# A change to a kernel

A Trainium2 kernel in raw Bass. Each change is traced through the code before it is run; then its result is given, and at the end why.

## The inputs

From the reference program:

~~~python
kernel_name = 'mk_metaformer_d1_conv_nhwc128_2ec4f1'
~~~

The reference program's inputs, by name, type and shape:

~~~text
x: float32 [4, 32, 128, 128]
L0_conv_key_w: float32 [1, 16, 16, 9, 2]
L0_conv_key_skip_w: float32 [1, 16]
L0_conv_key_skip_b: float32 [16]
L0_conv_query_w: float32 [1, 16, 16, 9, 2]
L0_conv_query_skip_w: float32 [1, 16]
L0_conv_query_skip_b: float32 [16]
L0_conv_value_w: float32 [1, 16, 16, 9, 2]
L0_conv_value_skip_w: float32 [1, 16]
L0_conv_value_skip_b: float32 [16]
L0_conv_proj_w: float32 [16, 1, 32, 17, 2]
L0_conv_proj_skip_w: float32 [16, 1]
L0_conv_proj_skip_b: float32 [1]
L0_conv_norm1_g: float32 [1]
L0_conv_norm1_b: float32 [1]
L0_conv_attn_norm_g: float32 [1]
L0_conv_attn_norm_b: float32 [1]
L0_conv_norm2_g: float32 [1]
L0_conv_norm2_b: float32 [1]
L0_conv_mixer_w1: float32 [1, 1, 32, 17, 2]
L0_conv_mixer_skip_w1: float32 [1, 1]
L0_conv_mixer_skip_b1: float32 [1]
L0_conv_mixer_norm_g1: float32 [1]
L0_conv_mixer_norm_b1: float32 [1]
L0_conv_mixer_w2: float32 [1, 1, 32, 17, 2]
L0_conv_mixer_skip_w2: float32 [1, 1]
L0_conv_mixer_skip_b2: float32 [1]
L0_conv_mixer_norm_g2: float32 [1]
L0_conv_mixer_norm_b2: float32 [1]
L0_conv_mixer_out_g: float32 [1]
L0_conv_mixer_out_b: float32 [1]
L0_ffn_W: float32 [128, 128]
L0_ffn_V: float32 [128, 128]
L0_ffn_gamma: float32 [128]
L0_ffn_beta: float32 [128]
~~~

## The kernel

This version passes the check below. Parts that the changes do not touch are left out, as marked.

~~~python
from contextlib import ExitStack
import numpy as np
import concourse.bass as bass
from concourse import mybir
F32 = mybir.dt.float32
I32 = mybir.dt.int32
ALU = mybir.AluOpType
ACT = mybir.ActivationFunctionType
AX = mybir.AxisListType
NT, H, W = 128, 128, 128
NB, TB = 4, 32
NH, HG = 16, 4
MH, MW = 32, 16
MODES = MW * 2 * MH
LH, LW = 16, 8
NF = 65
PIX = H * W
LN_C_EPS, EPS = 1e-6, 1e-5
XC = 8
XR = H // XC
LN_POOL = [4, 8] + 6 * [12]
G4 = NT // 4
# ... lines 23 to 27 left out
LN_POOL_N = [sum(LN_POOL[:c]) // 4 for c in range(XC + 1)]
LN_ACT_N = [4 * c - LN_POOL_N[c] for c in range(XC + 1)]
LAG_P2, LAG_M2 = 5, 7
MIX_RING = 5
WR_AFTER = [0, 0, 0, 0, 5, 10, 13, 16]
XN_OUT = 4 * ["xn_0_3"] + 2 * ["xn_4_5"] + 2 * ["xn_6_7"]
MIX_ACT = 4
XA_AFTER = {3: (0,), 11: (1,), 15: (2,), 23: (3,), 27: (4,), 31: (5, 6, 7)}
LAG_TR, LAG_MV, LAG_W, LAG_WX, LAG_SQ = 6, 7, 8, 9, 10
STEPS, BURN = 16, 8
G0_EARLY, WARM = 11, 4
BM_ACT, LEAD = 2, 6
ROOTS_1 = XC + 6
GUESS = 0.5
Q = H // STEPS
CHUNKS = TB * Q
GR = NB
TOL = 1e-5
FUNCS = [("c", 0), ("c", 32)] + [("c", k) for k in range(1, 32)] + [("s", k) for k in range(1, 33)]
ROWS = ([("c", k) for k in range(33)] + [("s", k) for k in range(1, 33)]
        + [("c", k) for k in range(33, 65)] + [("s", k) for k in range(33, 64)])
SCALARS = ["norm1_g", "attn_norm_g", "attn_norm_b", "norm2_g", "norm2_b", "mixer_norm_g1",
           "mixer_norm_b1", "mixer_norm_g2", "mixer_out_g", "mixer_out_b", "mixer_skip_w1",
           "mixer_skip_b1", "mixer_skip_w2"]
ROW_AT = {n: (i, 1) for i, n in enumerate(SCALARS)}
for _i, _n in enumerate(["query_skip_w", "key_skip_w", "value_skip_w", "proj_skip_w"]):
    ROW_AT[_n] = (len(SCALARS) + NH * _i, NH)
ROW_W = len(SCALARS) + 4 * NH
ROW_AT["mixer_w1"] = (ROW_W, MH * 17 * 2)
ROW_AT["mixer_w2"] = (ROW_W + MH * 17 * 2, MH * 17 * 2)
ROW_N = ROW_W + 2 * MH * 17 * 2
def constants():
    n = np.arange(128)
    def func(f, k):
        a = 2 * np.pi * n * k / 128
        return np.cos(a) if f == "c" else np.sin(a)
    half = np.array([2 ** -0.5 if f == "c" and k in (0, 32) else 1 for f, k in FUNCS])
# ... lines 65 to 100 left out
CONST, CONST_AT = constants()
def metaformer(nc, t, out):
# ... lines 103 to 106 left out
    with ctx:
        def sb(name, shape, dt=F32):
            return ctx.enter_context(nc.sbuf_tensor(name, shape, dt))
        def sem(name):
            return ctx.enter_context(nc.semaphore(name))
        PS = ctx.enter_context(nc.psum_tensor("PS", [128, 8, 512], F32))
        CST = sb("CST", [128, CONST.shape[1]])
        def const(name):
            a, n = CONST_AT[name]
            return CST[:, a:a + n]
# ... lines 117 to 119 left out
        def const_on(name, n):
            a = CONST_AT[name][0]
            return CST[:, a:a + n]
# ... lines 123 to 127 left out
        SML = sb("SML", [128, 2624])
        FLAG = sb("FLAG", [1, 1], I32)
        def flat(a):
            n = 1
            for k in a.shape:
                n *= k
            names = "abcde"[:len(a.shape)]
            v = a.rearrange(" ".join(names) + " -> (" + " ".join(names) + ")") if len(names) > 1 else a
            return v.unsqueeze(0)
# ... lines 137 to 168 left out
        PRM = BIG3[:, 12544:12544 + ROW_N]
# ... lines 170 to 186 left out
        PROD_AT = [(BIG2, 6144 + 1536 * k) for k in range(6)] + [(BIG3, 10336), (BIG3, 2144)]
        def prod(n):
            tile, a = PROD_AT[n % 8]
            return tile[:, a:a + 1536].rearrange("p (w k h) -> p w k h", k=3, h=MH)
# ... lines 191 to 198 left out
        x1m = BIG3[:, 4352:5440].rearrange("t (h v w) -> t h v w", v=2, w=17)
        z2 = BIG3[:, 5440:6528].rearrange("t (h v w) -> t h v w", v=2, w=17)
        z2q = BIG3[:, 0:1024]
        z2g = BIG3[:, 1024:1056]
        z2t = BIG3[:, 6528:7616].rearrange("t (h v w) -> t h v w", v=2, w=17)
        ta2 = BIG3[:, 12288:16384].rearrange("k (g n) -> k g n", n=H)
        st2 = BIG3[:, 10240:10240 + NT * 6].rearrange("h (t k) -> h t k", k=6)
        row_scale = BIG1[:, :].rearrange("d (c h t) -> d c h t", c=XC, t=XR)
        def w_bank(g):
            return 2 + g % 2 if g < G4 - 4 else 8 - G4 + g
        def scale_of(g):
            return row_scale[:, g // 4, :, 4 * (g % 4):4 * (g % 4) + 4]
        wx_step = BIG3[:, :].rearrange("d (b q j t) -> d b q j t", b=NB, q=Q, t=TB)
        def wx(g):
            v = BIG3[:, :].rearrange("d (b h t) -> d b h t", b=NB, t=TB)
            return v[:, 4 * g // TB, :, 4 * g % TB:4 * g % TB + 4]
# ... lines 215 to 223 left out
        v_t = SML[:, 1408:1536]
# ... lines 225 to 236 left out
        def s(name):
            if name not in scn:
                scn[name] = len(scn)
                assert len(scn) <= 54
            return sc[:, scn[name]:scn[name] + 1]
        def prm(name):
            a, n = ROW_AT[name]
            return PRM[:, a:a + n]
        def modes(a):
            return a.rearrange("t (w v h) -> t w v h", v=2, h=MH)
        z3_1 = BIG3[:, 4096:5632].rearrange("t (w k h) -> t w k h", k=3, h=MH)
        z3_2 = BIG3[:, 9216:10752].rearrange("t (w k h) -> t w k h", k=3, h=MH)
        wy_rows = nc.dram_tensor("wy_rows", [NH, 3 * MW * MH], F32).ap()
        rs_rows = nc.dram_tensor("rs_rows", [XC, H, XR], F32).ap()
        xn_tok = nc.dram_tensor("xn_rows", [NT, H, W], F32).ap()
        xn_row = xn_tok.rearrange("t h w -> h t w")
        sems = {}
        def S(name):
            if name not in sems:
                sems[name] = sem(name)
            return sems[name]
        def bank(k):
            return PS[:, k, :]
        cx_ps = PS[:, 0:2, :].rearrange("t a n -> t (a n)")
        y_ps = PS[:, 2:4, :].rearrange("t a n -> t (a n)")
        modes_ps = PS[:, 4:6, :].rearrange("t a n -> t (a n)")
        P2_N = [min(P2_T, NT - P2_T * g) for g in range((NT + P2_T - 1) // P2_T)]
        X1_AT = {k: ((k - 1) // 7, 68 * ((k - 1) % 7)) for k in range(1, 16)} | {0: (2, 68), 16: (2, 102)}
        def four(x, n):
            u, j = n // 2, n % 2
            return x[:, 8 * u:8 * u + 8, :].rearrange("h (a j t) w -> h a j (t w)", a=2, j=2)[:, :, j, :]
        def four_at(n):
            t = 8 * (n // 2) + 2 * (n % 2)
            return [t, t + 1, t + 4, t + 5]
        def columns(g):
            return x_t[:, :, 4 * g:4 * g + 4].rearrange("t h w -> t w h")
        def halves(k):
            return bank(k).rearrange("h (a x) -> h a x", a=2)
        def emptied(e, name, n):
            if (n + 1) // 2:
                e.wait_ge(S(name + "_act"), (n + 1) // 2)
            if n // 2:
                e.wait_ge(S(name + "_dve"), n // 2)
        def empty(e, name, n0, n1, move):
            act = e is scalar_engine
            for n in range(n0, n1):
                if (n % 2 == 0) == act:
                    e.wait_ge(S(name + "_filled"), n + 1)
                    move(e, n).then_inc(S(name + ("_act" if act else "_dve")), 1)
        def copy(e, o, i):
            return e.activation(o, i, ACT.Copy) if e is scalar_engine else e.tensor_copy(o, i)
        def move_rs(e, n):
            b, t = P1_T * P1_AT[n] // TB, P1_T * P1_AT[n] % TB
            return copy(e, rs[:, b, :, t:t + P1_T], PS[:, n % 4, :].rearrange("w (t f) -> w f t", t=P1_T))
        def mode_parts():
            v = PS[:, 4:6, :].rearrange("t a (k s v w) -> t s w v (a k)", k=8, s=2, v=2)
            yield slice(0, 16), v[:, 0]
            yield slice(31, 16, -1), v[:, 1, :, :, 1:16]
            yield slice(16, 17), v[:, 1, :, :, 0:1]
        def move_rx(e, n):
            return copy(e, rx[:, 4 * n:4 * n + 4, :].rearrange("f j t -> f (j t)"), bank(n % 4))
        def move_zt(base):
            return lambda e, n: copy(e, zt[:, :, 4 * n:4 * n + 4],
                                     PS[0:64, base + n % 4, :].rearrange("k (p t) -> k t p", p=4))
        def move_ta(ta, base):
            return lambda e, n: copy(e, ta[:, 4 * n:4 * n + 4, :].rearrange("k g n -> k (g n)"),
                                     bank(base + n % 4))
        def move_p2(e, n):
            k = P2_N[n]
            return copy(e, p2[:, :, P2_T * n:P2_T * n + k],
                        PS[:, 6 + n % 2, 0:33 * k].rearrange("w (t f) -> w f t", f=33))
        def move_lnw(e, n):
            return copy(e, ln_w[:, n % 2].rearrange("w (h t) -> w h t", t=4),
                        bank(n % 2).rearrange("w (t h) -> w h t", t=4))
        def at(states, g, j):
            return states[:, :, bass.ds(j, 1), TB * g:TB * g + TB]
        def start_kept(g):
            a, b = TB * g, TB * g + TB
            last = y_s[:, :, STEPS - 1, a:b]
            yield start_a[:, 1:Q, a:b], last[:, 0:Q - 1, :]
            yield start_a[:, 0, a + 1:b], last[:, Q - 1, 0:TB - 1]
        def sums(g, dj):
            return PS[:, g + GR * dj, 0:Q * TB].rearrange("d (q j t) -> d q j t", q=Q, t=TB)
        def unrolled(n, turn):
            for i in range(1, n):
                turn(i)
        def recur(e, sweep, results=None, judge=None):
            def looped(n, turn):
                with e.Fori(1, n) as i:
                    turn(i)
# ... lines 327 to 398 left out
            def results(turn):
                for g in range(G4):
                    sp.wait_ge(S("result"), turn * G4 + g + 1)
                    sp.dma_start(out_row[:, 4 * g:4 * g + 4, :],
                                 a0[:, 4 * g:4 * g + 4, :]).then_inc(S("stored"), 16)
# ... lines 404 to 413 left out
            def link(ins):
                seq[0] += 1
                ins.then_inc(S("pool_seq"), 1)
                pool.wait_ge(S("pool_seq"), seq[0])
# ... lines 418 to 422 left out
            def lows(v):
                return v.rearrange("n w (q h) -> n w q h", h=8)[:, :, 0::3, :]
            def a(part):
                return w_val[:, :, 1:9, part].rearrange("n (k h) w -> n w k h", k=2)
            def b(part):
                return lows(w_proj[:, :, 1:1 + LW, part].rearrange("n h w -> n w h"))
# ... lines 429 to 497 left out
        def _(pe):
            def mm(o, l, rhs, start=True, stop=True, **k):
                return pe.matmul(o, l, rhs, start=start, stop=stop, **k)
            def tr(o, i):
                n = i.partition_size() if callable(i.partition_size) else i.partition_size
                return pe.matmul(o, i, ident[0:n, 0:n], is_transpose=True, start=True, stop=True)
            def gram(b, q0, q1):
                for q in range(q0, q1):
                    v = rs[:, b, 4 * q:4 * q + 4, :].rearrange("w f t -> w (f t)")
                    last = mm(PS[:, 7, 128 * b:128 * b + 128], v, v, q == 0, q == 31)
                if q1 == 32:
                    last.then_inc(S("gram"), 1)
# ... lines 510 to 554 left out
            def low_gram(j0, j1):
                for j in range(j0, j1):
                    f = rx[0:64 if j == 0 else 128, j, :]
                    mm(PS[:, 0, 0:128], f, f, j == 0, False)
# ... lines 559 to 577 left out
            def attend(hg, ks=(0, 1)):
                for k in ks:
                    pe.wait_ge(S("prod"), 2 * HG * hg + HG * (k + 1))
                    for a in range(2):
                        for b in range(NB):
                            tb = slice(TB * b, TB * b + TB)
                            v = prod(4 * hg + b)[:, 8 * k:8 * k + 8]
                            rhs = v[:, :, 0::2, :] if a else v[:, :, 1:2, :].to_broadcast([128, 8, 2, MH])
                            last = mm(PS[tb, 2 + k, :], prob_t[:, hg, tb], rhs, hg == 0 and a == 0,
                                      hg == 3 and a == 1, skip_group_check=True)
                return last
# ... lines 589 to 615 left out
                last = mm(PS[tb, 6, 0:32], fold, gx[:, tb])
            last.then_inc(S("gf_filled"), 1)
            attend(3, [1])
            mm(PS[0:1, 7, 0:1], ones[0:1, 0:1], ones[0:1, 0:1]).then_inc(S("y_filled"), 1)
            pe.wait_ge(S("gf"), 1)
            mm(PS[:, 6, 256:384], cft, gf).then_inc(S("k1_filled"), 1)
            pe.wait_ge(S("dg"), 1)
            mm(PS[:, 6, 384:512], ones, dg).then_inc(S("bc_filled"), 1)
            def transposes(i, z3, n, zb):
                if n % 4 == 0:
                    pe.wait_ge(S(f"z3_{i}"), n // 4 + 1)
                for p in range(4 * n, 4 * n + 4):
                    part, w = p // 16, p % 16
                    last = tr(PS[0:64, zb + n % 4, 128 * (p % 4):128 * (p % 4) + 128], z3[:, w, 1 - part:3 - part, :])
                last.then_inc(S(f"zt{i}_filled"), 1)
            def rows(i, ta, tb):
                for n in range(8):
                    if n >= 4:
                        emptied(pe, f"ta{i}", n - 3)
                    for g in range(4 * n, 4 * n + 4):
                        last = mm(PS[:, tb + n % 4, 128 * (g % 4):128 * (g % 4) + 128],
                                  zt[:, 4 * g:4 * g + 4, :], fr[0:64, :])
                    last.then_inc(S(f"ta{i}_filled"), 1)
            pe.wait_ge(S("acft"), 1)
            for g in range(32):
                if g >= 4:
# ... lines 642 to 662 left out
            pe.wait_ge(S("a0"), 32)
            def pair(u, ta, banks, filled):
                for a in range(2):
                    for j in range(2):
                        rows = slice(64 * j, 64 * j + 64)
                        last = mm(PS[:, banks[j], 256 * a:256 * a + 256], ta[rows, 2 * u + a, :],
                                  block_w[rows, 256 * j:256 * j + 256])
                        if a:
                            last.then_inc(S(filled), 1)
# ... lines 672 to 687 left out
            pe.wait_ge(S("u_sum"), G4)
            for k, (bk, a) in X1_AT.items():
                n = 68 if 0 < k < 16 else 34
                o, fn = PS[:, bk, a:a + n], p2[:, k, :]
                cos = col_modes[:, 0:34].unsqueeze(1).to_broadcast([128, n // 34, 34])
                last = mm(o, fn, cos, True, k == 0)
                if k:
                    sin = col_modes[:, 34:102] if k < 16 else col_modes[:, 68:102]
                    last = mm(o, p2[:, 16 + k, :], sin, False, True)
                if k in (7, 14, 16):
                    last.then_inc(S("x1_filled"), 1)
                if k == 7:
                    pe.wait_ge(S("rowsq"), 1)
                    mm(PS[:, 3, 0:1], dg, ones[:, 0:1]).then_inc(S("sq_filled"), 1)
            def skip_factors(n):
                if n == 4:
                    pe.wait_ge(S("dg2"), 1)
                    mm(PS[:, 3, 128:256], ones, dg)
                    pe.wait_ge(S("z0"), 1)
                    tr(PS[0:64, 3, 256:384], z0).then_inc(S("z0t_filled"), 1)
                if n == 7:
                    pe.wait_ge(S("z0t"), 1)
                    mm(PS[:, 3, 384:512], fr[0:64, :], z0t).then_inc(S("g0_filled"), 1)
            for n in range(8):
                if n >= 4:
                    emptied(pe, "zt2", n - 3)
                transposes(2, z3_2, n, 4)
                skip_factors(n)
            emptied(pe, "zt2", 8)
            pe.wait_ge(S("g0"), 1)
            rows(2, ta2, 0)
            emptied(pe, "ta2", 8)
            for i in range(G4 + LAG_W):
                if i < G4 and i % 2 == 0:
                    if i >= 4:
                        pe.wait_ge(S("x1"), i - 2)
                    pair(i // 2, ta2, [4 + i % 4, 5 + i % 4], "b2_filled")
                g = i - LAG_TR
                if 0 <= g < G4:
                    pe.wait_ge(S("x1"), 2 * (g // 2) + 2)
                    if g >= 2:
                        pe.wait_ge(S("lnw"), g - 1)
                    for j in range(4):
                        last = tr(PS[:, g % 2, 128 * j:128 * j + 128], a0[:, 4 * g + j, :])
                    last.then_inc(S("lnw_filled"), 1)
                g = i - LAG_W
                if g >= 0:
# ... lines 735 to 737 left out
                    elif g >= 2:
                        pe.wait_ge(S("wx"), g - 1)
                    mm(bank(w_bank(g)), w_t, ln_w[:, g % 2]).then_inc(S("wx_filled"), 1)
            pe.wait_ge(S("bn"), G4)
            mm(PS[:, 7, 511:512], v_t, ones[:, 0:1]).then_inc(S("v_sum_filled"), 1)
            for k in range(WARM):
                mm(bank(5), v_t, CST[:, 0:512])
            def from_last(g):
                a, b = TB * g, TB * g + TB
                last = y_s[:, :, STEPS - 1, a:b]
                mm(PS[:, g, 0:1], v_t, s("zero"))
                mm(PS[:, g, 1:TB], v_t, last[:, Q - 1, 0:TB - 1])
                return mm(PS[:, g, TB:Q * TB], v_t, last[:, 0:Q - 1, :])
            def sweep(k0, j0, turns):
                for dj in range(0 if j0 == 0 else 1, 2):
                    for g in range(GR):
                        pe.wait_ge(S("state"), GR * (k0 + dj - 1) + g + 1)
                        (mm(sums(g, dj), v_t, at(y_s, g, j0)) if dj else from_last(g)).then_inc(S("vy"), 1)
                def turn(i):
                    for dj in range(2):
                        for g in range(GR):
                            pe.wait_ge(S("state"), i * (2 * GR) + (GR * (k0 + dj) + g + 1 - GR))
                            mm(sums(g, dj), v_t, at(y_s, g, i * 2 + (j0 + dj - 1))).then_inc(S("vy"), 1)
                turns((STEPS - j0) // 2, turn)
            def results(turn):
                for g in range(G4):
                    if turn or g >= 8:
                        pe.wait_ge(S("result"), turn * G4 + g - 7)
                    if turn == 0 and g < 2 * GR:
                        pe.wait_ge(S("state"), GR * (BURN + STEPS - 1) + max(1, g + 1 - GR))
                    for j in range(4):
                        last = tr(PS[:, g % 8, 128 * j:128 * j + 128],
                                  y_s[:, :, :, 4 * g + j].rearrange("d q j -> d (q j)"))
                    last.then_inc(S("yt_filled"), 1)
            def judge(p):
                pe.wait_ge(S("gap"), 1)
                tr(PS[0:1, 0, 0:128], s("gap")).then_inc(S("gap_filled"), 1)
            recur(pe, sweep, results, judge)
        @block.scalar
        def _(act):
            def load_table(function):
                act.activation(sc[0:1, 59:60], ident[0:1, 0:1], function)
            roots = [0]
            def root(o, i, eps=None):
                roots[0] += 1
                act.wait_ge(S("root_of"), roots[0])
                if eps is None:
                    act.activation(o, i, ACT.Sqrt).then_inc(S("root"), 1)
                else:
                    act.activation(o, i, ACT.Sqrt, bias=s(eps)).then_inc(S("root"), 1)
            def spectra(c):
                for n in range(4 * c, 4 * c + 4):
                    act.wait_ge(S("rs_filled"), n + 1)
                    move_rs(act, n).then_inc(S("rs"), 1)
# ... lines 792 to 849 left out
            act.wait_ge(S("pt_filled"), 1)
            act.activation(prob_t.rearrange("p g t -> p (g t)"), bank(4), ACT.Copy).then_inc(S("prob_t"), 1)
            load_table(ACT.Sqrt)
            act.wait_ge(S("cx_filled"), 1)
            act.activation(cx, cx_ps, ACT.Copy).then_inc(S("cx"), 1)
            act.wait_ge(S("cx"), 1)
            act.activation(sq_dump, cx, ACT.Square, accum_out=s("p_cx")).then_inc(S("p_cx"), 1)
            act.wait_ge(S("gram"), 4)
            for i in range(4):
# ... lines 859 to 869 left out
            act.wait_ge(S("ma"), 1)
            act.activation(ztmp, ma, ACT.Square, accum_out=s("p_ma")).then_inc(S("p_ma"), 1)
            def mix_columns(g):
                act.activation(x_mix[:, g % MIX_RING], columns(g), ACT.Copy).then_inc(S("x_mix_act"), 1)
# ... lines 874 to 877 left out
            for g in range(32):
                if g == 6:
                    act.wait_ge(S("zw"), 1)
                    act.activation(ztmp, zw, ACT.Square, accum_out=s("p_z1")).then_inc(S("p_z1"), 1)
                if g == 14:
                    root(s("r1"), s("rt"))
# ... lines 884 to 900 left out
            load_table(ACT.Sqrt)
            act.wait_ge(S("z2"), 1)
            act.activation(z2q.rearrange("t (k w) -> t k w", w=MW),
                           z2.rearrange("t h v w -> t (h v) w")[:, :, 1:17], ACT.Square,
                           accum_out=s("p_z2")).then_inc(S("p_z2"), 1)
            root(s("r2"), s("rt"))
            root(s("ro"), s("rt"))
            def bm1_act(g):
                for n in range(4 * g, 4 * g + BM_ACT):
                    last = act.activation(m1[:, n, :], m1[:, n, :], ACT.Copy, scale=bet[:, n:n + 1])
                last.then_inc(S("bm1_act"), 1)
            empty(act, "zt2", 0, 8, move_zt(4))
            act.wait_ge(S("ka0"), G4)
            act.wait_ge(S("bet"), 1)
            for g in range(LEAD):
                bm1_act(g)
            empty(act, "ta2", 0, 8, move_ta(ta2, 0))
            for i in range(G4 + LAG_SQ):
                if i % 4 == 1 and 0 <= i // 4 - 1 < XC:
                    c = i // 4 - 1
                    root(ln_r[:, XR * c:XR * c + XR], ln_tmp[:, c % 2, :], "eps_t")
                g = i - LAG_MV
                if 0 <= g < G4:
                    if g >= 2:
                        act.wait_ge(S("wx_filled"), g - 1)
                    act.wait_ge(S("lnw_filled"), g + 1)
# ... lines 927 to 930 left out
                if g >= 0:
                    act.wait_ge(S("pivot"), 1)
                    act.wait_ge(S("wx"), g + 1)
                    act.activation(scale_of(g), wx(g), ACT.Square, bias=s("npiv"),
                                   accum_out=bn_sq[:, g:g + 1]).then_inc(S("bn"), 1)
            root(s("bs"), s("rt"))
            act.wait_ge(S("bn_ab"), 1)
            act.wait_ge(S("bn"), G4)
            def sweep(k0, j0, turns):
                for dj in range(2):
                    for g in range(GR):
# ... lines 942 to 944 left out
                        else:
                            act.wait_ge(S("vy_wx"), GR * (k0 + dj - 1) + g + 1)
                            act.activation(at(y_s, g, j0 + dj), sums(g, dj), ACT.Sigmoid,
                                           bias=s("bb")).then_inc(S("state"), 1)
                def turn(i):
                    for dj in range(2):
                        if dj and j0 == 0 and type(i) is int and 2 * i + dj == STEPS - 1:
                            act.wait_ge(S("start_kept"), 2 * GR)
                        for g in range(GR):
                            act.wait_ge(S("vy_wx"), i * (2 * GR) + (GR * (k0 + dj - 1) + g + 1))
                            act.activation(at(y_s, g, i * 2 + (j0 + dj)), sums(g, dj),
                                           ACT.Sigmoid, bias=s("bb")).then_inc(S("state"), 1)
# ... lines 957 to 959 left out
        def _(dve):
            seq = [0]
            def link(ins):
                seq[0] += 1
                ins.then_inc(S("dve_seq"), 1)
                dve.wait_ge(S("dve_seq"), seq[0])
            TT, TS, STT = dve.tensor_tensor, dve.tensor_scalar, dve.scalar_tensor_tensor
            roots = [0]
            def ask_root(i, eps):
                TS(s("rt"), i, eps, None, ALU.add).then_inc(S("root_of"), 1)
            def inv_root(o, i, eps, times=None):
                ask_root(i, eps)
                take_root(o, times)
            def take_root(o, times=None):
                roots[0] += 1
                dve.wait_ge(S("root"), roots[0])
                link(dve.reciprocal(o, o))
                if times is not None:
                    link(TT(o, o, times, ALU.mult))
            def ln_rows(c, src, rows):
                for row in rows:
                    last = dve.bn_stats(ln_st[:, c % 2, row, :], src[:, XR * c + row, :])
                return last
            def ln_moments(c, src, rows, keep):
                st = ln_st[:, c % 2]
                link(ln_rows(c, src, rows))
                d, dd, v = ln_tmp[:, 4, :], ln_tmp[:, 5, :], ln_tmp[:, 6, :]
                TT(ln_tmp[:, 2 + c % 2:7:4 - c % 2, :].rearrange("p k v -> p v k"), st[:, :, 1:3], st[:, :, 4:6], ALU.add)
                link(TT(d, st[:, :, 1], st[:, :, 4], ALU.subtract))
                link(STT(dd, d, 0.25, d, ALU.mult, ALU.mult))
                keep = keep[:, XR * c:XR * c + XR] if keep is not None else ln_tmp[:, c % 2, :]
                STT(keep, v, 1.0 / W, dd, ALU.mult, ALU.add).then_inc(S("root_of"), 1)
            def ln_coefs(c, done):
                roots[0] += 1
                dve.wait_ge(S("root"), roots[0])
                rs, b = ln_r[:, XR * c:XR * c + XR], ln_b[:, XR * c:XR * c + XR]
                link(dve.reciprocal(rs, rs))
                STT(b, ln_tmp[:, 2 + c % 2, :], -0.5, rs, ALU.mult, ALU.mult).then_inc(S(done), 1)
                dve.wait_ge(S(done), c + 1)
# ... lines 999 to 1074 left out
            def products(hg, k0=0, b0=0, b1=None):
                if hg >= 2:
                    dve.wait_ge(S("prod_used"), hg - 1)
                for k in range(k0, 2):
                    w = slice(8 * k, 8 * k + 8)
                    for b in range(b0 if k == k0 else 0, NB if k or b1 is None else b1):
                        TT(prod(4 * hg + b)[:, w], xrep[:, b, w], wr[:, hg, w], ALU.mult).then_inc(S("prod"), 1)
                    if b1 is not None:
                        return
# ... lines 1084 to 1118 left out
            inv_root(s("al"), s("va"), EPS, prm("attn_norm_g"))
            TS(dg, ident, s("al"), None, ALU.mult).then_inc(S("dg"), 1)
            link(dve.tensor_copy(y_m, y_ps))
            link(TT(s("x0"), s("al"), s("al"), ALU.mult))
# ... lines 1123 to 1126 left out
            link(TT(s("kappa"), s("rm"), prm("mixer_skip_w1"), ALU.mult))
            TS(dg, ident, s("kappa"), None, ALU.mult).then_inc(S("kap_dg"), 1)
            TT(s("sm"), s("rm"), s("al"), ALU.mult)
            dve.wait_ge(S("mixer_in"), 32)
# ... lines 1131 to 1151 left out
            dve.wait_ge(S("z3_1"), 1)
            TS(z3_1[:, :, 0, :], z3_1[:, :, 2, :], -1.0, None, ALU.mult).then_inc(S("z3_1"), 1)
            link(TT(s("cu"), prm("mixer_skip_w1"), prm("norm2_b"), ALU.mult))
            link(TT(s("cu"), s("cu"), prm("mixer_norm_b1"), ALU.add))
# ... lines 1156 to 1167 left out
                    dve.wait_ge(S("m1"), i - 2)
                    for n in four_at(i - 3):
                        last = dve.bn_stats(st2[:, n, :], m1[:, n, :])
            link(last)
            TT(kap, st2[:, :, 1], st2[:, :, 1], ALU.mult)
            TT(bet, st2[:, :, 4], st2[:, :, 4], ALU.mult)
            link(TT(dg, st2[:, :, 2], st2[:, :, 5], ALU.add))
            link(TT(kap, kap, bet, ALU.add))
            STT(dg, kap, float(W // 2), dg, ALU.mult, ALU.add).then_inc(S("rowsq"), 1)
            for bk, k0, n in ((0, 1, 7), (1, 8, 7), (2, 15, 1)):
                dve.wait_ge(S("x1_filled"), bk + 1)
                v = PS[:, bk, 0:68 * n].rearrange("t (k s w) -> t s k w", s=2, w=34)
                dve.tensor_copy(x1m[:, k0:k0 + n].rearrange("t h v w -> t h (v w)"), v[:, 0])
                dve.tensor_copy(x1m[:, 32 - k0:32 - k0 - n:-1].rearrange("t h v w -> t h (v w)"), v[:, 1])
            dve.tensor_copy(x1m[:, 0].rearrange("t v w -> t (v w)"), PS[:, 2, 68:102])
            link(dve.tensor_copy(x1m[:, 16].rearrange("t v w -> t (v w)"), PS[:, 2, 102:136]))
            w2 = prm("mixer_w2").rearrange("t (h w v) -> t v h w", v=2, w=17)
            TT(z2[:, :, 0, :], x1m[:, :, 0, :], w2[:, 0], ALU.mult)
            TT(z2[:, :, 1, :], x1m[:, :, 0, :], w2[:, 1], ALU.mult)
            TT(z2t[:, :, 0, :], x1m[:, :, 1, :], w2[:, 1], ALU.mult)
            link(TT(z2t[:, :, 1, :], x1m[:, :, 1, :], w2[:, 0], ALU.mult))
            TT(z2[:, :, 0, :], z2[:, :, 0, :], z2t[:, :, 0, :], ALU.subtract)
            TT(z2[:, :, 1, :], z2[:, :, 1, :], z2t[:, :, 1, :], ALU.add).then_inc(S("z2"), 1)
            dve.wait_ge(S("z2"), 1)
            gg = z2g
            TT(gg[:, 0:15], z2[:, 1:16, 0, 0], z2[:, 31:16:-1, 0, 0], ALU.add)
            TT(gg[:, 15:30], z2[:, 1:16, 1, 0], z2[:, 31:16:-1, 1, 0], ALU.subtract)
            link(dve.tensor_copy(gg[:, 30:32], z2[:, 16, :, 0]))
            link(TT(gg, gg, gg, ALU.mult))
            link(dve.tensor_reduce(s("g2"), gg, AX.X, ALU.add))
            link(TS(s("g2"), s("g2"), 0.5, None, ALU.mult))
            dve.wait_ge(S("p_z2"), 1)
            link(STT(s("v2"), s("p_z2"), 2.0, s("g2"), ALU.mult, ALU.add))
            ask_root(s("v2"), EPS)
            k2, mean1 = prm("mixer_skip_w2"), s("mean1")
            link(TT(z2t.rearrange("t h v w -> t (h v w)"), z2.rearrange("t h v w -> t (h v w)"),
                    x1m.rearrange("t h v w -> t (h v w)"), ALU.mult))
            dve.tensor_reduce(s("cov"), z2t.rearrange("t h v w -> t (h v) w")[:, :, 1:17], AX.XY, ALU.add)
            link(dve.tensor_reduce(s("cov0"), z2t[:, 1:32, :, 0], AX.XY, ALU.add))
            link(STT(s("cov"), s("cov"), 2.0, s("cov0"), ALU.mult, ALU.add))
            link(STT(s("kc"), s("cov"), 2.0, k2, ALU.mult, ALU.mult))
            dve.tensor_copy(mean1, x1m[:, 0, 0, 0:1])
            link(TT(s("m1sq"), x1m[:, 0, 0, 0:1], x1m[:, 0, 0, 0:1], ALU.mult))
            dve.wait_ge(S("sq_filled"), 1)
            link(STT(s("vm1"), PS[:, 3, 0:1], 1.0 / PIX, s("m1sq"), ALU.mult, ALU.subtract))
            link(TS(s("kv"), s("vm1"), k2, k2, ALU.mult, ALU.mult))
            TT(s("cb"), prm("mixer_out_b"), prm("attn_norm_b"), ALU.add)
            take_root(s("r2"), prm("mixer_norm_g2"))
            link(STT(s("x0"), s("v2"), s("r2"), s("kc"), ALU.mult, ALU.add))
            link(STT(s("x0"), s("x0"), s("r2"), s("kv"), ALU.mult, ALU.add))
            inv_root(s("ro"), s("x0"), EPS, prm("mixer_out_g"))
            link(TT(s("alpha"), s("ro"), s("r2"), ALU.mult))
            for part in range(2):
                last = STT(z3_2[:, :, 1 + part, :], z2[:, :, part, 1:17].rearrange("t h w -> t w h"), s("alpha"),
                           ym[:, :, part, :], ALU.mult, ALU.add)
            last.then_inc(S("z3_2"), 1)
            dve.wait_ge(S("z3_2"), 1)
            TS(z3_2[:, :, 0, :], z3_2[:, :, 2, :], -1.0, None, ALU.mult).then_inc(S("z3_2"), 1)
            TS(dg, ident, s("ro"), k2, ALU.mult, ALU.mult).then_inc(S("dg2"), 1)
            link(TT(s("bt"), s("ro"), k2, ALU.mult))
            link(TT(s("x1"), s("bt"), mean1, ALU.mult))
            TS(z0.rearrange("t (v h) -> t v h", v=2)[:, 0, :], z2[:, :, 0, 0], s("alpha"), None, ALU.mult)
            link(TS(z0.rearrange("t (v h) -> t v h", v=2)[:, 1, :], z2[:, :, 1, 0], s("alpha"), None, ALU.mult))
            TT(z0[:, 0:1], s("cb"), s("x1"), ALU.subtract).then_inc(S("z0"), 1)
            empty(dve, "zt2", 0, 6, move_zt(4))
            dve.wait_ge(S("z0t_filled"), 1)
            dve.tensor_copy(bet, PS[:, 3, 128:256]).then_inc(S("bet"), 1)
            dve.tensor_copy(z0t, PS[0:64, 3, 256:384]).then_inc(S("z0t"), 1)
            empty(dve, "zt2", 6, 8, move_zt(4))
            dve.wait_ge(S("g0_filled"), 1)
            dve.tensor_copy(g0, PS[:, 3, 384:512]).then_inc(S("g0"), 1)
            empty(dve, "ta2", 0, 8, move_ta(ta2, 0))
            assert roots[0] == ROOTS_1
            for i in range(G4 + LAG_WX):
                g = i - 1
                if 0 <= g < G4:
                    v = four(a0, g)
                    dve.wait_ge(S("xm"), 2 * (g // 2) + 2)
                    dve.wait_ge(S("b2_filled"), g + 1)
                    TT(v, v, halves(4 + g % 4), ALU.add).then_inc(S("x1"), 1)
                    dve.wait_ge(S("x1"), g + 1)
                    if g % 4 == 3:
                        ln_moments(g // 4, a0, four_at(g % 4), None)
                    else:
                        ln_rows(g // 4, a0, four_at(g % 4))
                if i % 4 == 1 and 0 <= i // 4 - 1 < XC:
                    c = i // 4 - 1
# ... lines 1255 to 1259 left out
                if g >= 0:
# ... lines 1261 to 1263 left out
                    STT(wx(g), bank(w_bank(g)).rearrange("d (h t) -> d h t", t=4), 1.0, scale_of(g),
                        ALU.mult, ALU.mult, accum_out=bn_sum[:, g:g + 1]).then_inc(S("wx"), 1)
                    if g == 0:
                        dve.wait_ge(S("wx"), 1)
                        TS(s("npiv"), bn_sum[:, 0:1], -1.0 / (4 * H), None, ALU.mult).then_inc(S("pivot"), 1)
            dve.memset(start_b[:, 0, 0:NT:TB], 0.0)
            dve.wait_ge(S("bn"), G4)
# ... lines 1271 to 1279 left out
            dve.wait_ge(S("v_sum_filled"), 1)
            STT(s("bb_guess"), PS[:, 7, 511:512], GUESS, s("bb"), ALU.mult, ALU.add).then_inc(S("bn_ab"), 1)
            dve.wait_ge(S("bn_ab"), 1)
            def add_z(b, dj, j):
                STT(sums(b, dj), wx_step[:, b, :, bass.ds(j, 1), :], s("bs"), sums(b, dj),
                    ALU.mult, ALU.add).then_inc(S("vy_wx"), 1)
            def sweep(k0, j0, turns):
                for dj in range(0 if j0 == 0 else 1, 2):
                    for g in range(GR):
                        dve.wait_ge(S("vy"), GR * (k0 + dj - 1) + g + 1)
                        add_z(g, dj, j0 + dj)
                def turn(i):
                    for dj in range(2):
                        for g in range(GR):
                            dve.wait_ge(S("vy"), i * (2 * GR) + (GR * (k0 + dj - 1) + g + 1))
                            add_z(g, dj, i * 2 + (j0 + dj))
                turns((STEPS - j0) // 2, turn)
            def judge(k):
# ... lines 1298 to 1306 left out
                link(TT(start_b, start_b, start_b, ALU.mult))
                dve.tensor_reduce(s("gap"), start_b, AX.XY, ALU.max).then_inc(S("gap"), 1)
                dve.wait_ge(S("gap_filled"), 1)
                link(dve.tensor_reduce(sc[0:1, 63:64], PS[0:1, 0, 0:NT], AX.X, ALU.max))
                link(TS(sc[0:1, 63:64], sc[0:1, 63:64], TOL * TOL, None, ALU.is_le))
                TS(FLAG[0:1, 0:1], sc[0:1, 63:64], -1.0, 1.0, ALU.mult, ALU.add).then_inc(S("judged"), 1)
            def results(turn):
                if turn:
                    dve.wait_ge(S("stored"), 16 * G4)
                for g in range(G4):
                    dve.wait_ge(S("yt_filled"), turn * G4 + g + 1)
                    dve.wait_ge(S("x1_g0"), g + 1)
                    v = a0[:, 4 * g:4 * g + 4, :].rearrange("h t w -> h (t w)")
                    TT(v, v, bank(g % 8), ALU.subtract if turn == 1 else ALU.add).then_inc(S("result"), 1)
            recur(dve, sweep, results, judge)
_NAMES = ["x", "L0_conv_key_w", "L0_conv_key_skip_w", "L0_conv_query_w", "L0_conv_query_skip_w",
# ... lines 1323 to 1328 left out
def kernel(**inputs):
# ... lines 1330 to 1333 left out
    for name in _NAMES + ["const"]:
        a = np.ascontiguousarray(CONST if name == "const" else inputs[name])
        arrays[f"in_{name}"] = a
        tensors[name.replace("L0_conv_", "").replace("L0_ffn_", "")] = nc.dram_tensor(
            f"in_{name}", a.shape, mybir.dt.from_np(a.dtype), kind="ExternalInput").ap()
    out = nc.dram_tensor("out_x", inputs["x"].shape, F32, kind="ExternalOutput").ap()
# ... lines 1340 to 1343 left out
~~~

## The check

Each version is built for the chip and then run in the instruction-level simulator with its race detector on. The run must end, and the outputs must be finite and agree with the reference within bounds. A version can fail by a data race, a semaphore race, a deadlock, NaN or inf, wrong values, a read of memory that it has not written, or a refusal by the build. The simulator fills memory that was never written with NaN and refuses most reads of bytes that still belong to an earlier tile. The race detector takes semaphore waits and drains, with what follows from them, as order. Queue order serves between TensorE's matmuls and transposes, except in the row-tile case below; on another engine it does not order a compute instruction's write after an earlier compute instruction's read, whatever the distance. It also counts as data races, when nothing orders them, two engines on one PSUM bank and 32-partition quadrant, reads included; two matmuls from different row tiles of one tiling mode into one bank and quadrant; and two Pool instructions in which different Q7 cores both read or both write the same 16 partitions, the cores being counted from each operand's start partition. A wait on an engine's compute instruction covers its earlier compute instructions. Most reads of SBUF or PSUM bytes last written under another tensor's name are refused, padding included.

## Change 1, to the kernel above

~~~diff
--- before.py
+++ after.py
@@ -36,8 +36,9 @@
 LAG_TR, LAG_MV, LAG_W, LAG_WX, LAG_SQ = 6, 7, 8, 9, 10
 STEPS, BURN = 16, 8
 G0_EARLY, WARM = 11, 4
-BM_ACT, LEAD = 2, 6
+BM_ACT, LEAD, WARM_2 = 2, 6, 3
 ROOTS_1 = XC + 6
+Z3_OF = {1: (0, 4), 2: (0, 2, 4)}
 GUESS = 0.5
 Q = H // STEPS
 CHUNKS = TB * Q
@@ -261,7 +262,7 @@
         y_ps = PS[:, 2:4, :].rearrange("t a n -> t (a n)")
         modes_ps = PS[:, 4:6, :].rearrange("t a n -> t (a n)")
         P2_N = [min(P2_T, NT - P2_T * g) for g in range((NT + P2_T - 1) // P2_T)]
-        X1_AT = {k: ((k - 1) // 7, 68 * ((k - 1) % 7)) for k in range(1, 16)} | {0: (2, 68), 16: (2, 102)}
+        X1_AT = {0: (2, 68), 16: (2, 102)} | {k: ((k - 1) // 7, 68 * ((k - 1) % 7)) for k in range(1, 16)}
         def four(x, n):
             u, j = n // 2, n % 2
             return x[:, 8 * u:8 * u + 8, :].rearrange("h (a j t) w -> h a j (t w)", a=2, j=2)[:, :, j, :]
@@ -622,14 +623,14 @@
             pe.wait_ge(S("dg"), 1)
             mm(PS[:, 6, 384:512], ones, dg).then_inc(S("bc_filled"), 1)
             def transposes(i, z3, n, zb):
-                if n % 4 == 0:
-                    pe.wait_ge(S(f"z3_{i}"), n // 4 + 1)
+                if n in Z3_OF[i]:
+                    pe.wait_ge(S(f"z3_{i}"), Z3_OF[i].index(n) + 1)
                 for p in range(4 * n, 4 * n + 4):
                     part, w = p // 16, p % 16
                     last = tr(PS[0:64, zb + n % 4, 128 * (p % 4):128 * (p % 4) + 128], z3[:, w, 1 - part:3 - part, :])
                 last.then_inc(S(f"zt{i}_filled"), 1)
-            def rows(i, ta, tb):
-                for n in range(8):
+            def rows(i, ta, tb, n0=0, n1=8):
+                for n in range(n0, n1):
                     if n >= 4:
                         emptied(pe, f"ta{i}", n - 3)
                     for g in range(4 * n, 4 * n + 4):
@@ -694,7 +695,7 @@
                 if k:
                     sin = col_modes[:, 34:102] if k < 16 else col_modes[:, 68:102]
                     last = mm(o, p2[:, 16 + k, :], sin, False, True)
-                if k in (7, 14, 16):
+                if k in (7, 14, 15):
                     last.then_inc(S("x1_filled"), 1)
                 if k == 7:
                     pe.wait_ge(S("rowsq"), 1)
@@ -708,6 +709,9 @@
                 if n == 7:
                     pe.wait_ge(S("z0t"), 1)
                     mm(PS[:, 3, 384:512], fr[0:64, :], z0t).then_inc(S("g0_filled"), 1)
+            pe.wait_ge(S("root_of"), ROOTS_1 - 1)
+            for k in range(WARM_2):
+                mm(bank(1), v_t, CST[:, 0:512])
             for n in range(8):
                 if n >= 4:
                     emptied(pe, "zt2", n - 3)
@@ -715,13 +719,20 @@
                 skip_factors(n)
             emptied(pe, "zt2", 8)
             pe.wait_ge(S("g0"), 1)
-            rows(2, ta2, 0)
-            emptied(pe, "ta2", 8)
+            rows(2, ta2, 0, 0, 2)
             for i in range(G4 + LAG_W):
                 if i < G4 and i % 2 == 0:
                     if i >= 4:
                         pe.wait_ge(S("x1"), i - 2)
+                    if i < 4:
+                        emptied(pe, "ta2", 1)
+                    elif i == 4:
+                        emptied(pe, "ta2", 8)
                     pair(i // 2, ta2, [4 + i % 4, 5 + i % 4], "b2_filled")
+                    if i == 0:
+                        rows(2, ta2, 0, 2, 4)
+                    if i == 2:
+                        rows(2, ta2, 0, 4, 8)
                 g = i - LAG_TR
                 if 0 <= g < G4:
                     pe.wait_ge(S("x1"), 2 * (g // 2) + 2)
@@ -912,9 +923,11 @@
             empty(act, "zt2", 0, 8, move_zt(4))
             act.wait_ge(S("ka0"), G4)
             act.wait_ge(S("bet"), 1)
-            for g in range(LEAD):
-                bm1_act(g)
-            empty(act, "ta2", 0, 8, move_ta(ta2, 0))
+            bm1_act(0)
+            bm1_act(1)
+            for n in range(0, 8, 2):
+                empty(act, "ta2", n, n + 1, move_ta(ta2, 0))
+                bm1_act(2 + n // 2)
             for i in range(G4 + LAG_SQ):
                 if i % 4 == 1 and 0 <= i // 4 - 1 < XC:
                     c = i // 4 - 1
@@ -1174,20 +1187,38 @@
             link(TT(dg, st2[:, :, 2], st2[:, :, 5], ALU.add))
             link(TT(kap, kap, bet, ALU.add))
             STT(dg, kap, float(W // 2), dg, ALU.mult, ALU.add).then_inc(S("rowsq"), 1)
-            for bk, k0, n in ((0, 1, 7), (1, 8, 7), (2, 15, 1)):
-                dve.wait_ge(S("x1_filled"), bk + 1)
+            TT(s("cb"), prm("mixer_out_b"), prm("attn_norm_b"), ALU.add)
+            w2 = prm("mixer_w2").rearrange("t (h w v) -> t v h w", v=2, w=17)
+            k2, mean1 = prm("mixer_skip_w2"), s("mean1")
+            def x1_copies(bk, k0, n):
                 v = PS[:, bk, 0:68 * n].rearrange("t (k s w) -> t s k w", s=2, w=34)
                 dve.tensor_copy(x1m[:, k0:k0 + n].rearrange("t h v w -> t h (v w)"), v[:, 0])
-                dve.tensor_copy(x1m[:, 32 - k0:32 - k0 - n:-1].rearrange("t h v w -> t h (v w)"), v[:, 1])
+                return dve.tensor_copy(x1m[:, 32 - k0:32 - k0 - n:-1].rearrange("t h v w -> t h (v w)"), v[:, 1])
+            def z2_products(*parts):
+                for h in parts:
+                    for part in range(2):
+                        TT(z2[:, h, part, :], x1m[:, h, 0, :], w2[:, part, h], ALU.mult)
+                        last = TT(z2t[:, h, part, :], x1m[:, h, 1, :], w2[:, 1 - part, h], ALU.mult)
+                link(last)
+                for h in parts:
+                    TT(z2[:, h, 0, :], z2[:, h, 0, :], z2t[:, h, 0, :], ALU.subtract)
+                    last = TT(z2[:, h, 1, :], z2[:, h, 1, :], z2t[:, h, 1, :], ALU.add)
+                return last
+            dve.wait_ge(S("x1_filled"), 1)
+            x1_copies(0, 1, 7)
             dve.tensor_copy(x1m[:, 0].rearrange("t v w -> t (v w)"), PS[:, 2, 68:102])
             link(dve.tensor_copy(x1m[:, 16].rearrange("t v w -> t (v w)"), PS[:, 2, 102:136]))
-            w2 = prm("mixer_w2").rearrange("t (h w v) -> t v h w", v=2, w=17)
-            TT(z2[:, :, 0, :], x1m[:, :, 0, :], w2[:, 0], ALU.mult)
-            TT(z2[:, :, 1, :], x1m[:, :, 0, :], w2[:, 1], ALU.mult)
-            TT(z2t[:, :, 0, :], x1m[:, :, 1, :], w2[:, 1], ALU.mult)
-            link(TT(z2t[:, :, 1, :], x1m[:, :, 1, :], w2[:, 0], ALU.mult))
-            TT(z2[:, :, 0, :], z2[:, :, 0, :], z2t[:, :, 0, :], ALU.subtract)
-            TT(z2[:, :, 1, :], z2[:, :, 1, :], z2t[:, :, 1, :], ALU.add).then_inc(S("z2"), 1)
+            z2_products(slice(0, 8), slice(25, 32))
+            dve.tensor_copy(mean1, x1m[:, 0, 0, 0:1])
+            link(TT(s("m1sq"), x1m[:, 0, 0, 0:1], x1m[:, 0, 0, 0:1], ALU.mult))
+            dve.wait_ge(S("sq_filled"), 1)
+            link(STT(s("vm1"), PS[:, 3, 0:1], 1.0 / PIX, s("m1sq"), ALU.mult, ALU.subtract))
+            TS(s("kv"), s("vm1"), k2, k2, ALU.mult, ALU.mult)
+            dve.wait_ge(S("x1_filled"), 2)
+            x1_copies(1, 8, 7)
+            dve.wait_ge(S("x1_filled"), 3)
+            link(x1_copies(2, 15, 1))
+            z2_products(slice(8, 25)).then_inc(S("z2"), 1)
             dve.wait_ge(S("z2"), 1)
             gg = z2g
             TT(gg[:, 0:15], z2[:, 1:16, 0, 0], z2[:, 31:16:-1, 0, 0], ALU.add)
@@ -1199,29 +1230,22 @@
             dve.wait_ge(S("p_z2"), 1)
             link(STT(s("v2"), s("p_z2"), 2.0, s("g2"), ALU.mult, ALU.add))
             ask_root(s("v2"), EPS)
-            k2, mean1 = prm("mixer_skip_w2"), s("mean1")
-            link(TT(z2t.rearrange("t h v w -> t (h v w)"), z2.rearrange("t h v w -> t (h v w)"),
-                    x1m.rearrange("t h v w -> t (h v w)"), ALU.mult))
-            dve.tensor_reduce(s("cov"), z2t.rearrange("t h v w -> t (h v) w")[:, :, 1:17], AX.XY, ALU.add)
-            link(dve.tensor_reduce(s("cov0"), z2t[:, 1:32, :, 0], AX.XY, ALU.add))
+            STT(z2t[:, 1:32, :, 0], z2[:, 1:32, :, 0], 1.0, x1m[:, 1:32, :, 0], ALU.mult, ALU.mult, accum_out=s("cov0"))
+            link(STT(z2t.rearrange("t h v w -> t (h v) w")[:, :, 1:17], z2.rearrange("t h v w -> t (h v) w")[:, :, 1:17],
+                     1.0, x1m.rearrange("t h v w -> t (h v) w")[:, :, 1:17], ALU.mult, ALU.mult, accum_out=s("cov")))
             link(STT(s("cov"), s("cov"), 2.0, s("cov0"), ALU.mult, ALU.add))
             link(STT(s("kc"), s("cov"), 2.0, k2, ALU.mult, ALU.mult))
-            dve.tensor_copy(mean1, x1m[:, 0, 0, 0:1])
-            link(TT(s("m1sq"), x1m[:, 0, 0, 0:1], x1m[:, 0, 0, 0:1], ALU.mult))
-            dve.wait_ge(S("sq_filled"), 1)
-            link(STT(s("vm1"), PS[:, 3, 0:1], 1.0 / PIX, s("m1sq"), ALU.mult, ALU.subtract))
-            link(TS(s("kv"), s("vm1"), k2, k2, ALU.mult, ALU.mult))
-            TT(s("cb"), prm("mixer_out_b"), prm("attn_norm_b"), ALU.add)
             take_root(s("r2"), prm("mixer_norm_g2"))
             link(STT(s("x0"), s("v2"), s("r2"), s("kc"), ALU.mult, ALU.add))
             link(STT(s("x0"), s("x0"), s("r2"), s("kv"), ALU.mult, ALU.add))
             inv_root(s("ro"), s("x0"), EPS, prm("mixer_out_g"))
             link(TT(s("alpha"), s("ro"), s("r2"), ALU.mult))
-            for part in range(2):
-                last = STT(z3_2[:, :, 1 + part, :], z2[:, :, part, 1:17].rearrange("t h w -> t w h"), s("alpha"),
-                           ym[:, :, part, :], ALU.mult, ALU.add)
-            last.then_inc(S("z3_2"), 1)
-            dve.wait_ge(S("z3_2"), 1)
+            for half in (slice(0, 8), slice(8, 16)):
+                for part in range(2):
+                    last = STT(z3_2[:, half, 1 + part, :], z2[:, :, part, 1:17].rearrange("t h w -> t w h")[:, half],
+                               s("alpha"), ym[:, half, part, :], ALU.mult, ALU.add)
+                last.then_inc(S("z3_2"), 1)
+            dve.wait_ge(S("z3_2"), 2)
             TS(z3_2[:, :, 0, :], z3_2[:, :, 2, :], -1.0, None, ALU.mult).then_inc(S("z3_2"), 1)
             TS(dg, ident, s("ro"), k2, ALU.mult, ALU.mult).then_inc(S("dg2"), 1)
             link(TT(s("bt"), s("ro"), k2, ALU.mult))
@@ -1236,12 +1260,13 @@
             empty(dve, "zt2", 6, 8, move_zt(4))
             dve.wait_ge(S("g0_filled"), 1)
             dve.tensor_copy(g0, PS[:, 3, 384:512]).then_inc(S("g0"), 1)
-            empty(dve, "ta2", 0, 8, move_ta(ta2, 0))
             assert roots[0] == ROOTS_1
             for i in range(G4 + LAG_WX):
                 g = i - 1
                 if 0 <= g < G4:
                     v = four(a0, g)
+                    if g < 4:
+                        empty(dve, "ta2", 2 * g, 2 * g + 2, move_ta(ta2, 0))
                     dve.wait_ge(S("xm"), 2 * (g // 2) + 2)
                     dve.wait_ge(S("b2_filled"), g + 1)
                     TT(v, v, halves(4 + g % 4), ALU.add).then_inc(S("x1"), 1)
~~~

### Trace

1. The hunks, in order.
- Constants: `WARM_2 = 3`, `Z3_OF`.
- `X1_AT`: the order becomes k = 0, 16, 1..15; banks 0, 1, 2.
- `transposes` waits on `z3_i` through `Z3_OF`; `rows` takes a range of n.
- `x1_filled` rises at k = 7, 14, 15.
- PE: a wait on `root_of`, then three matmuls into bank 1 from `v_t` and `CST`.
- PE main loop: `rows(2, …)` is split around `pair`; banks 0..3, `ta2_act`, `ta2_dve`.
- ACT: `ta2` copies interleaved with `bm1_act`.
- DVE: `cb` moved up, bank copies split, `z2_products` in two parts, `mean1`, `vm1`, `kv` moved up.
- DVE: `cov` and `cov0` through `accum_out`; `z3_2` written in halves.
- DVE: `ta2` copies moved into loop trips g = 0..3.

2. The PE loop over `X1_AT`, run by hand.
- k = 0: bank 2, columns 68:102.
- k = 16: bank 2, columns 102:136.
- k = 1..7: bank 0, columns 0:476; `x1_filled` becomes 1 at k = 7.
- Then `pe.wait_ge(S("rowsq"), 1)` and the matmul into `PS[:, 3, 0:1]`.
- k = 8..14: bank 1; `x1_filled` becomes 2.
- k = 15: (15−1)//7 = 2 and 68·(14 % 7) = 0, so bank 2, columns 0:68, all 128 partitions; `x1_filled` becomes 3.

Does the start flag of k = 15 spoil k = 0 or k = 16? Both groups are finished, and the Trainium skill, "PSUM — Partial Sum Buffer", states that the flag clears the written-bits and leaves the data. The values survive.

3. The DVE reads of bank 2. After `dve.wait_ge(S("x1_filled"), 1)` come `x1_copies(0, 1, 7)`, then `tensor_copy(…, PS[:, 2, 68:102])` and `tensor_copy(…, PS[:, 2, 102:136])`. Are those bytes written by then? The increment sits on the last matmul of k = 7, and a wait covers earlier PE instructions, so k = 0 and k = 16 are complete.

Is the k = 15 matmul into the same bank ordered against these two reads?
- From PE to DVE: the copies wait only for value 1; k = 15 is signalled by value 3, which DVE awaits later, just before `x1_copies(2, 15, 1)`.
- From DVE to PE: the only PE wait inside the loop is on `rowsq`. DVE raises it on `STT(dg, kap, …).then_inc(S("rowsq"), 1)`, which comes before the copies. The `link` after the copies is awaited by DVE only. The next PE wait, on `root_of`, comes after k = 15.

The old code read all of bank 2 after `x1_filled` reached 3. Now a TensorE write to columns 0:68 and VectorE reads of columns 68:136 share bank 2 and all four quadrants with no order between them. The same skill page says a different address in one bank and quadrant still collides, and the check counts it as a data race. The missing order does not depend on the schedule.

4. Other early DVE accesses. Bank 0 is read after value 1, and PE next writes it in `rows`, behind `g0`. Bank 1 is read after value 2. `PS[:, 3, 0:1]` is read after `sq_filled`, and PE next writes bank 3 behind `dg2`, which DVE raises later. `cb` reads only `PRM` and is covered by later links before `z0` uses it.

5. `z2_products`. The first call takes h = 0..7 and 25..31. The rows of `x1m` written so far are 1..7, 31 down to 25, 0 and 16, all behind the `link`. The second call takes h = 8..24: rows 8..14 and 24..18 from bank 1, rows 15 and 17 from bank 2, row 16 from before, again linked. With `w2` as t v h w, part 0 gives `z2t[0] = x1m[1]·w2[1]` and part 1 gives `z2t[1] = x1m[1]·w2[0]`, which matches the subtract and add that follow. The unlinked tail of the first call is covered by the `m1sq` link, and `kv` by the link on `x1_copies(2, 15, 1)`. `z2` and `z2t` (BIG3 5440:7616) are now written while PE still reads `p2`. The placement of `p2` is left out, so this is not judged.

6. `cov` and `cov0`. Both STTs write disjoint columns of `z2t` (w = 0 and w = 1:17) after `dve.wait_ge(S("z2"), 1)`, which covers the earlier reads of `z2t`. The link on the second covers the first. The element sets equal those of the removed reductions. How `accum_out` folds with `mult, mult` on VectorE, the Trainium skill does not say.

7. The warm matmuls. `ROOTS_1` is 14 and is asserted before the loop. The last two requests are `ask_root(s("v2"))` and the one inside `inv_root(s("ro"), …)`, so value 13 is the `v2` request. That follows `x1_copies(1, 8, 7)`, so the read of bank 1 is done before the overwrite. The next user of bank 1 is `rows` on PE, with the start flag set. The writer of `v_t` is left out.

8. `z3_2` counts.
- n = 0, 1 read w = 0..7, planes 1:3, after value 1 (first half).
- n = 2, 3 read w = 8..15 after value 2.
- n = 4..7 read planes 0:2 after value 3, the negated plane, which is itself behind `wait_ge(S("z3_2"), 2)`.

`Z3_OF[1] = (0, 4)` yields values 1 and 2 as before. The counts agree.

9. The `ta2` interleave. `pair(0)` reads groups 0 and 1 and `pair(1)` reads groups 2 and 3. All lie in block n = 0, covered by `emptied(pe, "ta2", 1)`. Can the waits form a cycle?
- At i = 2, `rows` n = 4 needs act ≥ 1, n = 5 needs dve ≥ 1, n = 6 needs act ≥ 2, n = 7 needs dve ≥ 2.
- DVE copies n = 1 at g = 0 and n = 3 at g = 1. The trip between them needs `b2_filled` ≥ 1, from i = 0.
- At i = 4, `emptied(…, 8)` needs dve ≥ 4, the copy of n = 7 at g = 3. The trip g = 2 needs `b2_filled` ≥ 3, and `pair(1)` is issued before `rows(…, 4, 8)`.
- ACT issues `bm1_act` 2 and 3 after n = 0 and n = 2, neither of which waits on DVE's loop.

The producer of `xm` is left out. The printed lines hold no cycle.

10. Banks in that loop. `pair` uses banks 4..7 after `emptied(pe, "zt2", 8)`, one row tile per bank, while `rows` stays in banks 0..3. The `lnw` transposes (banks 0, 1, from i = 6) and `w_bank` (banks 2, 3, from i = 8) follow the full wait at i = 4. `ta2` overlaps `PRM` from 12544; its copies follow `ta2_filled`, which follows the wait on `g0`, raised after the DVE reads of `k2`. No conflict arises here.

11. Weighing. No new operand breaks a build rule in the printed lines, and steps 4 to 10 close or rest on unseen lines, but for the `accum_out` fold that step 6 leaves open. The fault of step 3 is present on every schedule and lies at the start of the changed region, ahead of the warm matmuls, the interleave and any value comparison. The race detector is expected to report the k = 15 matmul into bank 2 against the VectorE copies from `PS[:, 2, 68:136]` as a PSUM bank conflict.

Verdict before the run: it fails with a data race (chance of passing: 4 in 100).

### Result

The version failed with a data race.

~~~text
PsumBankConflict: PSUM bank conflict (core 0): PE WRITE(PS) and the earlier DVE READ(PS) both use PSUM bank 2, partitions 0-31, and nothing orders them: the earlier instruction is DVE instruction #493 and engine PE is only synchronized with DVE instructions through #488.
Prior Instruction I-4988 : DVE TensorCopy out=[dt.float32@BIG3_set+4896:[[16384, 128], [1, 34]]] in=[dt.float32@PS_set+1126:[[4096, 128], [1, 34]]]  update:S[dve_seq]++1
Current Instruction I-1849 :  PE Matmult out=[dt.float32@PS_set+1024:[[4096, 128], [1, 68]]] in=[dt.float32@CST_set+512:[[1415, 128], [0, 2], [1, 34]], dt.float32@BIG3_set+1920:[[16384, 128], [1, 128]]] start_tensor_calc=True stop_tensor_calc=False tile_size=(128, 128) tile_position=(0, 0) 
~~~

## Trying a fix

Step 3 found this fault. DVE #493, `BIG3_set+4896`, is the row 16 copy from bank 2 (1126 = 1024 + 102); PE's `PS_set+1024` is k = 15's cosine matmul. #488 is the `rowsq` STT. Early row 0 needs another bank; row 16 can wait for `x1_filled` 3.

~~~diff
--- before.py
+++ after.py
@@ -263,5 +263,5 @@
         modes_ps = PS[:, 4:6, :].rearrange("t a n -> t (a n)")
         P2_N = [min(P2_T, NT - P2_T * g) for g in range((NT + P2_T - 1) // P2_T)]
-        X1_AT = {0: (2, 68), 16: (2, 102)} | {k: ((k - 1) // 7, 68 * ((k - 1) % 7)) for k in range(1, 16)}
+        X1_AT = {0: (0, 476), 16: (2, 102)} | {k: ((k - 1) // 7, 68 * ((k - 1) % 7)) for k in range(1, 16)}
         def four(x, n):
             u, j = n // 2, n % 2
@@ -1207,6 +1207,5 @@
             dve.wait_ge(S("x1_filled"), 1)
             x1_copies(0, 1, 7)
-            dve.tensor_copy(x1m[:, 0].rearrange("t v w -> t (v w)"), PS[:, 2, 68:102])
-            link(dve.tensor_copy(x1m[:, 16].rearrange("t v w -> t (v w)"), PS[:, 2, 102:136]))
+            link(dve.tensor_copy(x1m[:, 0].rearrange("t v w -> t (v w)"), PS[:, 0, 476:510]))
             z2_products(slice(0, 8), slice(25, 32))
             dve.tensor_copy(mean1, x1m[:, 0, 0, 0:1])
@@ -1218,4 +1217,5 @@
             x1_copies(1, 8, 7)
             dve.wait_ge(S("x1_filled"), 3)
+            dve.tensor_copy(x1m[:, 16].rearrange("t v w -> t (v w)"), PS[:, 2, 102:136])
             link(x1_copies(2, 15, 1))
             z2_products(slice(8, 25)).then_inc(S("z2"), 1)
~~~

Row 0 takes columns 476:510 of bank 0, behind the 476 that k = 1..7 fill, and PE has finished that bank at `x1_filled` 1. Bank 2 is read only after value 3; the next link covers row 16 before the second products use it. Later start flags leave row 0's data. The remaining risk is a fault hidden behind this one: the unseen writer of `v_t` for the warm matmuls, the `accum_out` sums or the unseen producer of `xm`. The printed lines show none. Chance of passing: 85 in 100.

The patched version passed the check.

The run confirms that the patched version passes the simulator's check; it was not run on a chip. The patch cures the fault: bank 2 has no reader until the last matmul of k = 15 is done. It gives up only the early copy of row 16. "Early row 0 needs another bank" is too strong: a PE wait before k = 15, behind both copies, would order them too.

## Why change 1 failed

The rule is in the check and in the Trainium skill, "PSUM — Partial Sum Buffer": two engines on one bank and quadrant collide even at disjoint columns, with an error status and mostly wrong data for the reader. A chip run would be at risk whenever the two overlap in time (not run). Before the change, the copies out of bank 2 followed value 3 of `x1_filled`, raised on the loop's last matmul.

The trace in hindsight. The forecast was right, and step 3 decided it. Step 10 is wrong in one detail: `w_bank` gives banks 2 and 3 only for g below 28, and banks 4 to 7 for g = 28 to 31, after the last `pair`; the change does not touch that line.

Steps 5, 7 and 9 left the placement of `p2`, the writer of `v_t` and the producer of `xm` unjudged as left out, and step 6 left the `accum_out` fold open. The printed kernel answers that last one: its `STT(wx(g), …)` line uses `accum_out` with `mult, mult`, and `npiv` takes `bn_sum` from it as a plain sum. The patched version keeps all those lines, and in its run the simulator found no fault from them. The trace named no second fault.

To carry over. When a VectorE copy out of PSUM moves behind an earlier semaphore value, list every matmul still to come into the same bank and quadrant, whatever its columns, and find the wait that orders each against the copy.
